# A change to a kernel

A Trainium2 kernel in raw Bass. Each change is traced through the code before it is run; then its result is given, and at the end why.

## The inputs

From the reference program:

~~~python
kernel_name = 'mk_flamingo_gated_d2_seqx_r4_36c070'
~~~

The reference program's inputs, by name, type and shape:

~~~text
x: float32 [8, 256, 512]
ctx_2048: float32 [8, 256, 512]
g_xattn: float32 [2]
g_ffn: float32 [2]
L0_ffn_w_gate_up: float32 [4096, 512]
L0_ffn_w_proj: float32 [512, 2048]
L1_xattn_q_w: float32 [512, 512]
L1_xattn_q_b: float32 [512]
L1_xattn_k_w: float32 [512, 512]
L1_xattn_k_b: float32 [512]
L1_xattn_v_w: float32 [512, 512]
L1_xattn_v_b: float32 [512]
L1_xattn_k_img_w: float32 [512, 512]
L1_xattn_k_img_b: float32 [512]
L1_xattn_v_img_w: float32 [512, 512]
L1_xattn_v_img_b: float32 [512]
L1_xattn_o_w: float32 [512, 512]
L1_xattn_o_b: float32 [512]
L1_xattn_norm_q_w: float32 [512]
L1_xattn_norm_k_w: float32 [512]
L1_xattn_norm_k_img_w: float32 [512]
L1_ffn_w_norm: float32 [512]
L1_ffn_w_gv: float32 [4096, 512]
L1_ffn_w_out: float32 [512, 2048]
~~~

## The kernel

This version passes the check below. Parts that the changes do not touch are left out, as marked.

~~~python
from collections import namedtuple
from contextlib import ExitStack
import concourse.bass as bass
from concourse import mybir
ALU = mybir.AluOpType
ACT = mybir.ActivationFunctionType
F32 = mybir.dt.float32
BF16 = mybir.dt.bfloat16
F16 = mybir.dt.float16
AX_X = mybir.AxisListType.X
P = 128
D = 512
KD = D // P
HID = 2048
KH = HID // P
NB = 8
# ... lines 17 to 19 left out
NH = 16
DH = D // NH
HH = NH // 2
NG = NH // 4
# ... lines 24 to 26 left out
W_COLS = KD * 2 * HID + KH * D
# ... lines 28 to 35 left out
ld_k0 ld_k1 ld_v0 ld_v1 st_kv0 st_kv1 st_out0 st_out1
# ... lines 37 to 42 left out
    d_st d_line d_hw d_xr d_tq d_q d_sv d_qt d_qtr d_g d_gu d_sg d_u d_so d_tu d_u16 d_ut d_utr d_utv d_y d_res
# ... lines 44 to 79 left out
    def turn(self, turn, orders):
        for bank, names in zip((4, 5, 6, 7), orders):
            for name in names.split():
                batch = turn - self.raised[name][3]
                if batch in range(NB) and (name, batch) not in self.at:
                    self.put(bank, name, batch)
# ... lines 86 to 111 left out
def build(nc, x, ctx, ctxT, gates, w0, w1, wkv, wqo, vec, wnorm, cols, cst, masks, selq, selc, out):
    with ExitStack() as stack:
# ... lines 114 to 148 left out
        bufC = area(below, [("wqo", (2, KD * D), F32), ("F", (TB, D), F32), ("xn", (TB, D), F32), ("PT", (8, 2 * S), F32), ("OT", (KD, S), F32),
                            ("UT", (KH * P,), BF16), ("U16", (HID,), BF16), ("q16", (TB, D), BF16), ("QQ", (TB, D), BF16), ("SG", (2, D), F32),
# ... lines 151 to 171 left out
                 Ring([banks[5]], [("sum1", s.a_sumr, 2, 1, 2)] + probs_of(1, 0) + [("sum0", s.a_sumr, 2, 0, late)] + probs_of(1, 2)),
                 Ring([banks[6]], kv[2] + probs_of(2, 0) + [("ot0", s.a_otr, 3, 1, 2), ("xt0", s.a_xtr, 2, 0, 0)] + probs_of(2, 2)),
                 Ring([banks[7]], kv[3] + probs_of(3, 0) + [("ot1", s.a_otr, 3, 2, 2), ("xt1", s.a_xtr, 2, 1, 0)] + probs_of(3, 2))]
        def staged(b, i):
            return bufA["tmp"][:, i, :] if 4 * b + i < TB else bufA["kv"][:, i % 2, :]
        def bank_of_kv(b, i):
            return {(0, 1): 5, (NB - 1, 3): 1}.get((b, i), (1, 1, 6, 7)[i])
        raised = {"mt": (s.c_mtr, 1, 0, 1)}
        for j in range(8):
            raised[f"g{j}"], raised[f"v{j}"] = (s.d_sg, 8, j, 3), (s.d_u, 8, j, 3)
        for g in range(NG):
            raised[f"w{g}"] = (s.c_pvr, 4, g, 1)
        for k in range(2):
            for name, sem, lag in (("kt", s.c_ktr, 0), ("pq", s.c_qn, 0), ("xt", s.c_xtr, -1), ("qt", s.d_qtr, 2), ("po", s.c_xo, 2), ("y", s.d_res, 3)):
                raised[f"{name}{k}"] = (sem, 2, k, lag)
            raised[f"tq{k}"] = (s.c_qtr, 4, 2 * k + 1, 0)
            for n in range(2):
                raised[f"ut{k}.{n}"] = (s.d_utr, 4, 2 * k + n, 3)
        for t in range(TB):
            raised[f"bx{t}"] = (s.b_xl, 2, t, 0)
        raised["bs"], raised["vb"] = (s.b_me, 1, 0, 0), (s.c_vor, 1, 0, 0)
        places = Places(raised)
        places.last = {4: (s.a_pvr, 2 * NB), 5: (s.a_otr, 3 * NB - 2), 6: (s.b_xy, 2 * NB - 1), 7: (s.b_xy, 2 * NB),
                       2: (s.b_sg, 8 * NB - 1), 3: (s.b_h, 8 * NB - 1)}
        for b in range(NB):
            if b:
                places.put(4, "bs", b - 1)
            if b + 1 < NB:
                places.put(4, "bx0", b + 1)
                places.put(5, "bx1", b + 1)
            if b == 2:
                places.put(5, "vb", 0)
        for name in ("xt", "pq", "kt"):
            places.put(4, name + "0", 0)
            places.put(5, name + "1", 0)
        for n, name, batch in ((2, "tq0", 0), (3, "tq1", 0), (5, "xt0", 1), (4, "xt1", 1), (5, "bs", NB - 1)):
            places.put(n, name, batch)
        places.turn(1, ("pq0 kt0 w0 xt0", "pq1 tq1 w1 xt1", "mt tq0 w2", "kt1 w3"))
        places.turn(2, ("pq0 po0 w0", "po1 w1 qt1", "pq1 kt0 tq1 w2", "kt1 mt tq0 qt0 w3"))
        places.turn(3, ("g0 v1 g3", "v0 po1 v3", "", ""))
        places.put(4, "xt0", 3)
        places.put(5, "xt1", 3)
# ... lines 214 to 220 stand in the diff
                + [(f"{what}{j}", b) for j in range(6) for what in "gv"] + [("qt0", c), ("qt1", c)]
# ... lines 222 to 228 stand in the diff
            n, sem, value = places.at[name, batch]
            return banks[n], sem, value
        def keys_of(f):
            return bufW["K"][:, f % 2 * TB:(f % 2 + 1) * TB, :] if f else bufC["K0"]
        def xt_half(f, what):
            return bufB["XT"][:, 2 * (f % 2) + what, :].rearrange("p (k s) -> p k s", k=KD)
        def hx(q, what):
            return bufB["HX"][:, 2 * (q % 3) + what, :]
        UT = {(d, t): bufC["UT"] for d in range(NB) for t in range(TB)}
        QQ = {d: bufC["QQ"] for d in range(NB)}
        for t in range(TB):
            UT[NB - 1, t] = bufC["PT"][:, 2 * t:2 * t + 2, :].rearrange("p a b -> p (a b)").bitcast(BF16)
        QQ[NB - 1] = bufC["PT"][:, 4, :].bitcast(BF16).rearrange("p (t d) -> p t d", t=TB)
        def xt_of(b, t):
            return X[:, (b * TB + t) * D:(b * TB + t + 1) * D]
        def sync_program(sp):
            def load_x(f):
                if f < NB:
                    sp.wait_ge((s.ld_x0, s.ld_x1)[f % 2], 16 * (f // 2))
                    sp.dma_start(X[:, f * TB * D:(f + 1) * TB * D].rearrange("p (t d) -> p t d", t=TB),
                                 x[f * TB:(f + 1) * TB, :, :].rearrange("t p d -> p t d")).then_inc((s.ld_x0, s.ld_x1)[f % 2], 16)
            def load_keys(f):
                if f < NB:
                    sp.wait_ge(s.a_st, max(0, 16 * (f - 1)))
                    sp.dma_start(bufA["KT"][:, f % 2 * KD:(f % 2 + 1) * KD, :], ctxT[:, f * KD * S:(f + 1) * KD * S]
                                 ).then_inc((s.ld_kt0, s.ld_kt1)[f % 2], 16)
            def load_values(f):
                if f < NB:
                    sp.wait_ge(s.a_pv, max(0, 2 * (f - 1)))
                    sp.dma_start(bufA["RV"][:, f % 2 * TB:(f % 2 + 1) * TB, :], ctx[f * TB:(f + 1) * TB, :, :].rearrange("t p d -> p t d")
                                 ).then_inc((s.ld_rv0, s.ld_rv1)[f % 2], 16)
            def load_w0(n):
                if n < 3 * NB:
                    sp.wait_ge(s.a_sg, max(0, n - 2))
                    sp.dma_start(scrA["raw0"][:, n % 3, :], w0[:, n * UNIT:(n + 1) * UNIT]
                                 ).then_inc((s.ld_w00, s.ld_w01, s.ld_w02)[n % 3], 16)
            def load_w1(n):
                if n < 3 * NB:
                    sp.wait_ge(s.a_abs, max(0, n - 1))
                    sp.dma_start(scrA["raw1"][:, n % 2, :], w1[:, n * UNIT:(n + 1) * UNIT]).then_inc((s.ld_w1a, s.ld_w1b)[n % 2], 16)
            def store_kv(b, i):
                n = 4 * b + i
# ... lines 271 to 328 left out
            for n in range(3 * NB):
# ... lines 330 to 335 left out
                sp.dma_start(bufB["raw"][:, n % 2, :], w1[:, n * UNIT:(n + 1) * UNIT]).then_inc((s.ld_w1a, s.ld_w1b)[n % 2], 16)
# ... lines 337 to 358 left out
        def tensor_program(pe):
# ... lines 360 to 386 left out
            def a_max_turn(turn, b, half):
                pe.wait_ge(*ringA[0].freed(f"mt{half}", turn))
# ... lines 389 to 448 left out
            def a_turn_out(turn, b):
                pe.wait_ge(s.a_pvr, 2 * b + 2)
                for t in range(TB):
                    pe.wait_ge(*ringA[6 + t].freed(f"ot{t}", turn))
                    turned(banks[6 + t], [bufA["OT"][:, g, t * P:(t + 1) * P] for g in range(NG)], keep["identf"]).then_inc(s.a_ot, 1)
# ... lines 454 to 580 left out
            def b_project(b, p):
# ... lines 582 to 585 left out
                for t in range(TB):
                    if p == 0:
                        pe.wait_ge(*((s.b_xy, 2 * b - 1 + t) if b else (s.a_otr, 3 * NB - 1 + t)))
                    for i in range(2):
                        m = 2 * p + i
                        for what in range(2):
                            mm = pe.matmul(banks[6 + t], hx(q, what)[:, i * S + t * P:i * S + (t + 1) * P], W0[:, UP_AT + m * D:UP_AT + (m + 1) * D],
                                           start=(m == 0 and what == 0), stop=(m == KH - 1 and what == 1))
# ... lines 594 to 643 left out
            def c_scores(b, g):
                QT, KT = (bufW[n][:, b % 2 * KD + g, :] for n in ("QT", "KT"))
                pe.wait_ge(s.c_qtr, 4 * b + 4)
                pe.wait_ge(s.c_ktr, 2 * b + 2)
                pe.wait_ge(s.c_scr, 4 * b + g)
                if b == 0:
                    pe.wait_ge(s.b_h, 8 * NB)
                pe.wait_ge(s.c_ex, 8 * b)
                for t in range(TB):
                    for j in range(4):
                        mm = pe.matmul(banks[j][:, t * S:(t + 1) * S], part(QT, j)[:, t * P:(t + 1) * P], part(KT, j),
                                       start=(t == 0), stop=(t == 1), skip_group_check=True)
                mm.then_inc(s.c_sc, 1)
            def c_max_turn(b):
                to, sem, value = bank_c("mt", b)
                pe.wait_ge(sem, value)
                pe.wait_ge(s.c_mhl, b + 1)
                for t in range(TB):
                    mm = pe.transpose(as16(to, BF16)[:, t * P:(t + 1) * P], bufC["MHL"][:, t, :], keep["identb"])
                mm.then_inc(s.c_mt, 1)
            def c_probs(b, g):
                QT, KT = (bufW[n][:, b % 2 * KD + g, :] for n in ("QT", "KT"))
                pe.wait_ge(s.c_mtr, b + 1)
                pe.wait_ge(s.c_scr, 4 * b + 4)
                for kb in range(TB):
                    for j in range(4):
                        pe.wait_ge(s.c_ex, 8 * b + max(0, 2 * (g - 1) + j // 2 + 1))
                        pe.matmul(banks[j][:, kb * S:(kb + 1) * S], part(KT, j)[:, kb * P:(kb + 1) * P], part(QT, j),
                                  start=(kb == 0), stop=False, skip_group_check=True)
                for kb in range(TB):
                    for j in range(4):
                        mm = pe.matmul(banks[j][:, kb * S:(kb + 1) * S], part(keep["selc"], j)[:, g, :], part(bufC["MT"], j),
                                       start=False, stop=True, skip_group_check=True)
                        if kb == 1:
                            mm.then_inc(s.c_st, 1)
            def c_weigh(b, g):
                to, sem, value = bank_c(f"w{g}", b)
                pe.wait_ge(sem, value)
                pe.wait_ge((s.ld_v0, s.ld_v1)[b % 2], 16 * (b // 2 + 1))
                pe.wait_ge(s.c_ex, 8 * b + 2 * g + 2)
                for what in range(2):
                    for kb in range(TB):
                        for j in range(4):
                            h = 4 * g + j
                            lhs = keep["ones"] if what else bufW["V"][:, b % 2 * TB + kb, h * DH:(h + 1) * DH]
                            mm = pe.matmul(part(to, j)[:, what * S:(what + 1) * S], lhs, bufC["PT"][:, h % 8, kb * S:(kb + 1) * S],
                                           start=(kb == 0), stop=True, skip_group_check=True)
                mm.then_inc(s.c_pv, 1)
            def d_value_gate(d, j):
                t, n = j // 4, j % 4
                pe.wait_ge(s.d_qtr, 2 * d + t + 1)
                for name, col, done in ((f"g{j}", HID + n * D, s.d_g), (f"v{j}", n * D, s.d_gu)):
                    to, sem, value = bank_c(name, d)
                    pe.wait_ge(sem, value)
                    for k in range(KD):
                        at = k * 2 * HID + col
                        mm = pe.matmul(to, QQ[d][:, t, k * P:(k + 1) * P], W1[:, at:at + D],
                                       start=(k == 0), stop=(k == KD - 1))
                    mm.then_inc(done, 1)
# ... lines 703 to 716 left out
            def d_out_product(d, t, first=0, end=KH):
                to, sem, value = bank_c(f"y{t}", d)
                pe.wait_ge(sem, value)
                for k in range(first, end):
                    if k == 0:
                        pe.wait_ge(s.d_utr, 4 * d + 2 * t + 1)
                    if k == KH // 2 and (d, t) == (NB - 1, 1):
                        pe.wait_ge(s.d_utv, 1)
                    elif k == KH // 2:
                        pe.wait_ge(s.d_utr, 4 * d + 2 * t + 2)
                    mm = pe.matmul(to, UT[d, t][:, k * P:(k + 1) * P], W1[:, UP_AT + k * D:UP_AT + (k + 1) * D],
                                   start=(k == 0), stop=(k == KH - 1))
                if end == KH:
                    mm.then_inc(s.d_y, 1)
# ... lines 731 to 766 left out
            c_scores(0, 0)
            b_project(NB - 1, 6)
            c_turn_x(1)
            c_scores(0, 1)
            b_project(NB - 1, 7)
            b_sum_squares(NB - 1)
            c_scores(0, 2)
            c_project_q(1, 0)
            c_scores(0, 3)
            c_project_q(1, 1)
            c_max_turn(0)
            c_turn_k(1)
            c_probs(0, 0)
            c_turn_q(1)
            c_probs(0, 1)
            c_weigh(0, 0)
            c_probs(0, 2)
            c_weigh(0, 1)
            c_probs(0, 3)
            c_weigh(0, 2)
            c_turn_x(2)
            c_weigh(0, 3)
            c_scores(1, 0)
            c_project_q(2, 0)
            c_scores(1, 1)
            c_project_q(2, 1)
            c_scores(1, 2)
            c_project_out(0, 0)
            c_turn_k(2)
            c_scores(1, 3)
            c_project_out(0, 1)
            c_max_turn(1)
            c_probs(1, 0)
            c_turn_q(2)
            c_probs(1, 1)
            c_weigh(1, 0)
            c_probs(1, 2)
            c_weigh(1, 1)
            c_probs(1, 3)
            c_weigh(1, 2)
            d_turn_q(0)
            c_weigh(1, 3)
            pe.wait_ge(s.b_w1, 3 * NB)
            for turn in range(3, NB):
                f, b, c, d = turn, turn - 1, turn - 2, turn - 3
                c_scores(b, 0)
                d_value_gate(d, 0)
                c_project_out(c, 0)
                d_value_gate(d, 1)
                c_scores(b, 1)
                c_project_out(c, 1)
                d_value_gate(d, 2)
                d_value_gate(d, 3)
                c_scores(b, 2)
                if turn == 3:
                    c_turn_x(3)
                c_turn_k(f)
                c_project_q(f, 0)
                d_value_gate(d, 4)
                d_value_gate(d, 5)
                c_scores(b, 3)
                c_project_q(f, 1)
                d_value_gate(d, 6)
                c_max_turn(b)
                d_value_gate(d, 7)
                c_probs(b, 0)
                c_turn_q(f)
                c_probs(b, 1)
                c_weigh(b, 0)
                d_turn_u(d, 0)
                c_probs(b, 2)
                c_weigh(b, 1)
                d_out_product(d, 0)
                d_turn_q(c)
                c_probs(b, 3)
                c_weigh(b, 2)
                d_turn_u(d, 1)
                if f + 1 < NB:
                    c_turn_x(f + 1)
                c_weigh(b, 3)
                d_out_product(d, 1)
            b, c, d = NB - 1, NB - 2, NB - 3
            c_scores(b, 0)
            d_value_gate(d, 0)
            c_project_out(c, 0)
            d_value_gate(d, 1)
            c_scores(b, 1)
            d_value_gate(d, 2)
# ... lines 855 to 869 stand in the diff
            c_weigh(b, 3)
            d_out_product(d, 0, KH // 2)
            c_project_out(b, 0)
            d_turn_u(d, 1)
            c_project_out(b, 1)
            d_turn_q(c)
            d_out_product(d, 1)
            for j in range(6):
                d_value_gate(c, j)
            d_turn_q(b)
            d_value_gate(c, 6)
            d_value_gate(c, 7)
            d_value_gate(b, 0)
            d_value_gate(b, 1)
            d_turn_u(c, 0)
            d_value_gate(b, 2)
            d_out_product(c, 0)
            d_value_gate(b, 3)
            d_turn_u(c, 1)
            d_value_gate(b, 4)
            d_value_gate(b, 5)
            d_out_product(c, 1, 0, KH // 2)
            d_turn_u(b, 0)
# ... lines 893 to 900 stand in the diff
                return act.activation(to, src, ACT.Copy)
            act.wait_ge(s.ld_gc, 32)
            act.activation(keep["tgate"], keep["gate"], ACT.Tanh).then_inc(s.gate, 1)
            def a_signs(b, u):
                n = 3 * b + u
                raw = scrA["raw0"][:, n % 3, :]
                act.wait_ge((s.ld_w00, s.ld_w01, s.ld_w02)[n % 3], 16 * (n // 3 + 1))
                act.wait_ge(s.a_r, max(0, n - 3))
                act.activation(scrA["a"][:, n % 4, :], raw, ACT.Abs).then_inc(s.a_ab, 1)
                act.activation(scrA["sg"][:, n % 4, :], raw, ACT.Sign).then_inc(s.a_sg, 1)
            def a_group_mean(b, u):
                n, first = 3 * b + u, 2
                act.wait_ge(s.a_r, max(0, n - 2))
                act.wait_ge(s.a_gs, n + 1)
                act.activation(scrA["s"][:, n % 3, :].rearrange("p (a b) -> p a b", a=2), bank[:, first:first + 2, :], ACT.Copy,
                               scale=1.0 / 64).then_inc(s.a_s, 1)
            def a_projected(b, i):
                n = 4 * b + i
                if n >= 2 * TB:
                    act.wait_ge((s.st_kv0, s.st_kv1)[n % 2], 16 * (n // 2))
                act.wait_ge(s.a_kv, n + 1)
                copy(staged(b, i), banks[bank_of_kv(b, i)]).then_inc(s.a_kvr, 1)
            def a_probs(b, g):
                for k, j in enumerate(by_bank):
                    h = 4 * g + j
                    act.wait_ge(s.a_sum, 2 * b + g // 2)
                    act.wait_ge(s.a_st, 16 * b + 4 * g + k + 1)
                    act.activation(bufA["PT"][:, h % 8, :], banks[4 + j][:, 0:TRI], ACT.Exp, scale=SCALE).then_inc(s.a_ex, 1)
            def a_weighed(b, half):
                act.wait_ge(s.a_ot, 3 * b)
                act.wait_ge(s.a_pv, 2 * b + half + 1)
                copy(bufA["OT"][:, 2 * half:2 * half + 2, :], banks[4].rearrange("p (a b) -> p a b", a=2)).then_inc(s.a_pvr, 1)
            def a_summed(b, half):
                act.wait_ge(s.a_ot, 3 * b)
                act.wait_ge(s.a_sum, 2 * b + half + 1)
                copy(scrA["SS"][:, half, :], banks[5][:, 0:S]).then_inc(s.a_sumr, 1)
            def a_queries(f, t):
                act.wait_ge(s.a_st, max(0, 16 * (f - 1)))
                act.wait_ge(s.a_xt, 2 * f + t + 1)
                copy(bufA["QT"][:, f % 2 * KD:(f % 2 + 1) * KD, t * P:(t + 1) * P], banks[6 + t].rearrange("p (a b) -> p a b", a=KD)
                     ).then_inc(s.a_xtr, 1)
            def a_abs_sum(b, u):
# ... lines 943 to 1055 left out
            def c_probs(b, g):
                for j in (0, 2):
                    h = 4 * g + j
                    act.wait_ge(s.c_pv, max(0, 4 * b + g - 1 if g >= 2 else 4 * (b - 1) + g + 3))
                    act.wait_ge(s.c_st, 16 * b + h + 2)
                    act.activation(bufC["PT"][:, h % 8:h % 8 + 2, :], bank[:, j:j + 2, :], ACT.Exp, scale=SCALE).then_inc(s.c_ex, 1)
# ... lines 1062 to 1069 left out
            def d_gate(d, j):
                t, n = j // 4, j % 4
                act.wait_ge(s.d_u, max(0, 8 * d + j - 1))
                act.wait_ge(s.d_sv, d + 1)
                act.wait_ge(s.d_g, 8 * d + j + 1)
                act.activation(bufC["SG"][:, n % 2, :], bank_c(f"g{j}", d)[0], ACT.Silu, scale=keep["sv"][:, d % 2, t:t + 1]).then_inc(s.d_sg, 1)
# ... lines 1076 to 1081 left out
            def d_round_u(d, t, n):
                half = bufW["u"][:, t, n * 1024:(n + 1) * 1024]
                act.wait_ge(s.d_so, 2 * d + t + 1)
                act.activation(half, half, ACT.Copy, bias=MAGIC, scale=keep["ss"][:, t, 5:6]).then_inc(s.d_tu, 1)
# ... lines 1086 to 1090 left out
            def both(what, d, t):
                what(d, t, 0)
                what(d, t, 1)
# ... lines 1094 to 1123 left out
            c_probs(0, 0)
            c_turn_q(1)
            c_probs(0, 1)
            c_probs(0, 2)
            c_probs(0, 3)
# ... lines 1129 to 1134 left out
            c_probs(1, 0)
            c_turn_q(2)
            c_probs(1, 1)
            c_probs(1, 2)
            c_probs(1, 3)
            d_turn_q(0)
            warm(ACT.Silu)
            for turn in range(3, NB):
                f, b, c, d = turn, turn - 1, turn - 2, turn - 3
                d_gate(d, 0)
                d_gate(d, 1)
                c_square_k(f, 0)
                c_square_k(f, 1)
                d_residual(d, 0)
                d_residual(d, 1)
                d_gate(d, 2)
                d_gate(d, 3)
                if turn == 3:
                    c_turn_x(3)
                c_turn_k(f)
                c_square_q(f, 0)
                d_gate(d, 4)
                both(d_round_u, d, 0)
                d_gate(d, 5)
                c_square_q(f, 1)
                d_gate(d, 6)
                d_gate(d, 7)
                warm(ACT.Exp)
                c_probs(b, 0)
                c_turn_q(f)
                c_probs(b, 1)
                both(d_turn_u, d, 0)
                c_probs(b, 2)
                both(d_round_u, d, 1)
                d_turn_q(c)
                c_probs(b, 3)
                both(d_turn_u, d, 1)
                if f + 1 < NB:
                    c_turn_x(f + 1)
                warm(ACT.Silu)
            b, c, d = NB - 1, NB - 2, NB - 3
            d_gate(d, 0)
# ... lines 1177 to 1186 stand in the diff
            c_probs(b, 1)
            both(d_turn_u, d, 0)
            c_probs(b, 2)
            c_probs(b, 3)
            warm(ACT.Silu)
            both(d_round_u, d, 1)
            both(d_turn_u, d, 1)
            d_residual(c, 0)
            d_residual(c, 1)
            d_turn_q(c)
            for j in range(6):
                d_gate(c, j)
            d_turn_q(b)
            both(d_round_u, c, 0)
            d_gate(c, 6)
            d_gate(c, 7)
            d_gate(b, 0)
            d_gate(b, 1)
            both(d_turn_u, c, 0)
            both(d_round_u, c, 1)
            d_gate(b, 2)
            d_residual(b, 0)
            d_gate(b, 3)
# ... lines 1210 to 1216 stand in the diff
            d_gate(b, 7)
            d_round_u(b, 1, 1)
            d_turn_u(b, 1, 0)
        def vector_program(v):
            own = Own(s.own)
            v.memset(bufA["MHL"].rearrange("p a b -> p (a b)"), 0.0)
            v.memset(keep["minus_half"], -0.5)
            v.memset(keep["ones"], 1.0).then_inc(s.const, 1)
            v.memset(bufA["count"].rearrange("p a b -> p (a b)"), 0.0)
            v.memset(keep["trip"], 0.0).then_inc(*own.up())
            v.wait_ge(*own.now())
            for n in range(2):
                v.memset(bufA["count"][:, n, n:n + 1], 1.0)
            for n in range(3):
                v.memset(keep["trip"][DH * n:DH * n + 1, :], 1.0)
            def stats(f, made, d=""):
                for t in range(TB):
                    bn = v.bn_stats(keep["stats" + d][:, t, :], xt_of(f, t))
                bn.then_inc(*own.up())
                v.wait_ge(*own.now())
                for t in range(TB):
                    bn = v.bn_aggr(keep["mv" + d][:, t, :], keep["stats" + d][:, t, :])
                bn.then_inc(*own.up())
                v.wait_ge(*own.now())
                v.tensor_scalar(keep["ve" + d], keep["mv" + d][:, :, 1], LN_EPS, None, ALU.add).then_inc(made, 1)
            def normed(f, t, xn, d=""):
                return v.tensor_scalar(xn[:, t, :], xt_of(f, t), keep["mv" + d][:, t, 0:1], keep["rstd" + d][:, t:t + 1],
                                       ALU.subtract, ALU.mult)
            def a_scores(b, g):
                NM = bufA["NM"][:, :, 8 * (g // 2):8 * (g // 2) + 8].rearrange("p t (j n) -> p t j n", n=2)
                v.wait_ge(s.a_sc, 4 * b + g + 1)
                for t in range(TB):
                    got = v.tensor_reduce(NM[:, t, :, g % 2], bank[:, 0:4, t * P:t * P + (t + 1) * P], AX_X, ALU.max, negate=True)
                got.then_inc(s.a_scr, 1)
            def a_max_parts(b, half):
                nm = bufA["NM"][:, :, 8 * half:8 * half + 8].rearrange("p t (j n) -> p t j n", n=2)
                hi, lo = (bufA["MHL"][:, 2 * half:2 * half + 2, :].rearrange("p t (j c) -> p t j c", c=DH)[:, :, :, 2 * n:2 * n + 2]
                          for n in range(2))
                v.wait_ge(s.a_scr, 4 * b + 2 * half + 2)
                v.wait_ge(s.a_mt, max(0, 2 * (b - 1) + half + 1))
                v.tensor_copy(hi, nm).then_inc(*own.up())
                v.wait_ge(*own.now())
# ... lines 1259 to 1427 left out
            for m, n in enumerate((KD * 2 * HID * P, KH * D * P)):
# ... lines 1429 to 1477 left out
            def c_scores(b, g):
                NM = bufC["NM"].rearrange("p t (j n) -> p t j n", n=NG)
                v.wait_ge(s.c_mhl, b)
                v.wait_ge(s.c_sc, 4 * b + g + 1)
                for t in range(TB):
                    got = v.tensor_reduce(NM[:, t, :, g], bank[:, 0:4, t * S:(t + 1) * S], AX_X, ALU.max, negate=True)
                got.then_inc(s.c_scr, 1)
            def c_max_parts(b):
                nm = bufC["NM"].rearrange("p t (j n) -> p t j n", n=NG)
                hi, lo = (bufC["MHL"].rearrange("p t (j c) -> p t j c", c=DH)[:, :, :, NG * n:NG * (n + 1)] for n in range(2))
# ... lines 1488 to 1492 left out
            def c_max_rows(b):
                v.wait_ge(s.c_st, 16 * b)
                v.wait_ge(s.c_mt, b + 1)
                v.tensor_copy(bufC["MT"], as16(bank_c("mt", b)[0], BF16)[:, 0:S]).then_inc(s.c_mtr, 1)
# ... lines 1497 to 1503 left out
            def c_weigh(b, g):
                to = bank_c(f"w{g}", b)[0]
                v.wait_ge(s.c_pv, 4 * b + g + 1)
                v.wait_ge(s.c_po, 2 * b)
                v.wait_ge(s.c_pvr, 4 * b + g)
                v.reciprocal(bufC["rec"], to[:, S:2 * S]).then_inc(*own.up())
                v.wait_ge(*own.now())
                v.tensor_tensor(bufC["OT"][:, g, :], to[:, 0:S], bufC["rec"], ALU.mult).then_inc(s.c_pvr, 1)
# ... lines 1512 to 1554 left out
                v.wait_ge(s.d_sg, max(0, 8 * (d - 1)))
                v.tensor_tensor(sc, sc, keep["ri"], ALU.mult).then_inc(*own.up())
                v.tensor_scalar(keep["sv"][:, d % 2, :], rs, keep["wscale"][:, 2:3], None, ALU.mult).then_inc(s.d_sv, 1)
                v.wait_ge(*own.now())
                for t in range(TB):
                    h = bufC["h"][:, t, :]
                    v.tensor_scalar(h, h, sc[:, t:t + 1], MAGIC, ALU.mult, ALU.add).then_inc(s.d_tq, 1)
                for t in range(TB):
                    v.wait_ge(s.d_tq, 2 * d + t + 1)
                    v.wait_ge(s.d_qt, max(0, 2 * (d - 1) + t + 1))
                    v.tensor_scalar(bufC["q16"][:, t, :], bufC["h"][:, t, :], MAGIC, 127.0, ALU.subtract, ALU.min).then_inc(s.d_q, 1)
            def d_value_gate(d, j):
                d_gated(d, j)
                d_largest(d, j)
            def d_gated(d, j):
                t, n = j // 4, j % 4
                v.wait_ge(s.d_sv, d + 1)
                v.wait_ge(s.d_gu, 8 * d + j + 1)
                v.wait_ge(s.d_sg, 8 * d + j + 1)
                v.scalar_tensor_tensor(out=bufW["u"][:, t, n * D:(n + 1) * D], in0=bank_c(f"v{j}", d)[0], scalar=keep["sv"][:, d % 2, t:t + 1],
                                       in1=bufC["SG"][:, n % 2, :], op0=ALU.mult, op1=ALU.mult).then_inc(s.d_u, 1)
            def d_largest(d, j):
                t, n = j // 4, j % 4
                apart = (d, t) == (NB - 1, 1) and n > 1
                if n % 2 or apart:
                    first, m = (n, n - 1) if apart else (n - 1, n // 2)
                    v.wait_ge(s.d_u, 8 * d + j + 1)
                    v.tensor_reduce(keep["um"][:, t, m:m + 1], bufW["u"][:, t, first * D:(n + 1) * D], AX_X, ALU.max, apply_absolute_value=True).then_inc(*own.up())
            def d_scale_u(d, t):
                am, sc, rs, so = ss[:, t, 4:5], ss[:, t, 5:6], ss[:, t, 6:7], keep["so"][:, d % 2, t:t + 1]
                parts = 3 if (d, t) == (NB - 1, 1) else 2
                v.wait_ge(*own.now())
                v.tensor_reduce(am, keep["um"][:, t, 0:parts], AX_X, ALU.max).then_inc(*own.up())
                v.wait_ge(*own.now())
                v.tensor_scalar(am, am, 1e-5, None, ALU.max).then_inc(*own.up())
                quantise_scale(am, sc, rs)
                v.tensor_scalar(so, rs, keep["wscale"][:, 3:4], keep["tgate"][:, 3:4], ALU.mult, ALU.mult).then_inc(s.d_so, 1)
            def d_integers16(d, t):
                for n in range(2):
                    v.wait_ge(s.d_tu, 4 * d + 2 * t + n + 1)
                    d_integers(d, t, n)
            def d_integers(d, t, n):
# ... lines 1597 to 1610 stand in the diff
            def d_store(d, t):
                v.wait_ge(s.d_y, 2 * d + t + 1)
                v.wait_ge(s.d_xr, 2 * d + t + 1)
                v.wait_ge(s.d_so, 2 * d + t + 1)
                v.scalar_tensor_tensor(out=xt_of(d, t), in0=bank_c(f"y{t}", d)[0], scalar=keep["so"][:, d % 2, t:t + 1], in1=xt_of(d, t),
                                       op0=ALU.mult, op1=ALU.add).then_inc(s.d_res, 1)
            def c_norm_x(f):
                v.wait_ge(s.c_xt, 2 * f)
                v.wait_ge(s.c_rstd, f + 1)
                for t in range(TB):
                    normed(f, t, bufC["xn"] if f else bufC["F"]).then_inc(s.c_xn, 1)
            def bias_rows(b):
                if b == 0:
                    v.wait_ge(s.ld_row, 16)
                    split_row(bufB["row"], bufB["left"], bufB["pos"][:, 0:D])
                if b == 1:
                    v.memset(bufB["left"], 1.0).then_inc(*own.up())
                    v.wait_ge(*own.now())
                    for k in range(KD):
                        got = v.tensor_scalar(vbs[:, k, :], vbs[:, k, :], keep["cols"][:, k:k + 1], None, ALU.mult)
                    got.then_inc(s.c_vb, 1)
                if b == 3:
                    v.wait_ge(s.c_vo, 1)
                    v.wait_ge(s.ld_row, 32)
                    v.tensor_tensor(bufB["row"], bank_c("vb", 0)[0], bufB["row"], ALU.add).then_inc(s.c_vor, 1)
                    v.wait_ge(s.c_vor, 1)
                    v.wait_ge(s.a_kb, TB * NB)
                    v.tensor_scalar(keep["row"], bufB["row"], keep["tgate"][:, 1:2], None, ALU.mult).then_inc(s.c_bias, 1)
            for b in range(NB):
                f, last = b + 1, b == NB - 1
                for p in range(8):
                    b_mult(b, p)
                    if p == 0 and b:
                        b_mean(b - 1)
                    if (b, p) == (0, 0):
                        a_reciprocals(NB - 1)
                    b_low(b, p)
                    if p:
                        b_add_square(b, p)
                    if p == 7:
                        b_fold(b)
                    if p == 0 and b:
# ... lines 1653 to 1686 left out
            c_scores(0, 0)
            c_scores(0, 1)
# ... lines 1689 to 1692 left out
            c_scores(0, 2)
            b_add_out(NB - 1, 0)
            b_add_out(NB - 1, 1)
            c_scores(0, 3)
# ... lines 1697 to 1700 left out
            c_weigh(0, 0)
            stats(2, s.c_ve)
            c_weigh(0, 1)
            c_norm_x(2)
            c_weigh(0, 2)
            c_weigh(0, 3)
            c_scores(1, 0)
            c_norm_k(2, 0)
            c_norm_k(2, 1)
            c_scores(1, 1)
            c_norm_q(2, 0)
            c_scores(1, 2)
            c_norm_q(2, 1)
            c_add_out(0, 0)
            c_scores(1, 3)
# ... lines 1716 to 1722 left out
            c_weigh(1, 0)
            d_inputs(0)
            c_weigh(1, 1)
            c_weigh(1, 2)
            c_weigh(1, 3)
            for turn in range(3, NB):
                f, b, c, d = turn, turn - 1, turn - 2, turn - 3
                c_scores(b, 0)
# ... lines 1731 to 1736 left out
                    c_norm_x(3)
                c_scores(b, 1)
                c_norm_k(f, 0)
                c_add_out(c, 1)
                c_norm_k(f, 1)
                d_value_gate(d, 2)
                v.wait_ge(s.c_xo, 2 * c + 2)
                d_spread(c)
                d_value_gate(d, 3)
                d_scale_u(d, 0)
                d_weighted(c)
                c_scores(b, 2)
                d_value_gate(d, 4)
                d_value_gate(d, 5)
                c_norm_q(f, 0)
                c_scores(b, 3)
                c_max_parts(b)
                d_value_gate(d, 6)
                c_max_rows(b)
                d_integers16(d, 0)
                c_norm_q(f, 1)
                d_value_gate(d, 7)
                d_scale_u(d, 1)
                d_peak(c)
                d_inputs(c)
                c_weigh(b, 0)
                if f + 1 < NB:
                    stats(f + 1, s.c_ve)
                c_weigh(b, 1)
                d_integers16(d, 1)
                d_store(d, 0)
                if f + 1 < NB:
                    c_norm_x(f + 1)
                c_weigh(b, 2)
                c_weigh(b, 3)
                d_store(d, 1)
            b, c, d = NB - 1, NB - 2, NB - 3
            c_scores(b, 0)
            d_value_gate(d, 0)
            c_add_out(c, 0)
            d_value_gate(d, 1)
            c_scores(b, 1)
            d_value_gate(d, 2)
            d_value_gate(d, 3)
            c_scores(b, 2)
            d_scale_u(d, 0)
            d_value_gate(d, 4)
            d_gated(d, 5)
            c_scores(b, 3)
            c_max_parts(b)
            d_largest(d, 5)
            d_gated(d, 6)
            c_max_rows(b)
            d_integers16(d, 0)
            d_value_gate(d, 7)
            c_add_out(c, 1)
            d_scale_u(d, 1)
            v.wait_ge(s.c_xo, 2 * c + 2)
            d_spread(c)
            c_weigh(b, 0)
            d_weighted(c)
            c_weigh(b, 1)
            d_peak(c)
            c_weigh(b, 2)
            c_weigh(b, 3)
            d_integers16(d, 1)
            d_inputs(c)
            d_store(d, 0)
            c_add_out(b, 0)
            c_add_out(b, 1)
            v.wait_ge(s.c_xo, 2 * b + 2)
            d_spread(b)
            d_weighted(b)
            d_peak(b)
            d_store(d, 1)
            d_value_gate(c, 0)
            d_inputs(b)
            d_value_gate(c, 1)
            d_value_gate(c, 2)
            d_value_gate(c, 3)
            d_scale_u(c, 0)
            d_value_gate(c, 4)
            d_value_gate(c, 5)
            d_integers16(c, 0)
            d_value_gate(c, 6)
            d_value_gate(c, 7)
            d_scale_u(c, 1)
            d_value_gate(b, 0)
            d_value_gate(b, 1)
            d_integers16(c, 1)
            d_value_gate(b, 2)
            d_value_gate(b, 3)
            d_store(c, 0)
            d_scale_u(b, 0)
            d_value_gate(b, 4)
            d_integers16(b, 0)
            d_value_gate(b, 5)
            d_value_gate(b, 6)
            d_value_gate(b, 7)
            d_scale_u(b, 1)
            d_last_integers(b, 1)
            d_store(b, 0)
            d_store(b, 1)
        def pool_program(pool):
            def inverse_root(to, src, n):
                return pool.tensor_tensor(to, src, keep["minus_half"][:, 0:n], ALU.pow)
            pool.wait_ge(s.const, 1)
            def a_add_bias(b, t):
                kv = staged(b, t)
                pool.wait_ge(s.ld_kb, 16)
                pool.wait_ge(s.a_kvr, 4 * b + t + 1)
                pool.tensor_tensor(kv, kv, keep["row"], ALU.add).then_inc(s.a_kb, 1)
            for f in range(NB):
                pool.wait_ge(s.a_ve, f + 1)
                inverse_root(keep["rstd"], keep["ve"], TB).then_inc(s.a_rstd, 1)
                a_add_bias(f, 0)
                a_add_bias(f, 1)
            def b_inverse(b):
                pool.wait_ge(s.b_me, b + 1)
                inverse_root(keep["yi"], keep["yv"], TB).then_inc(*own.up())
                pool.wait_ge(*own.now())
                pool.tensor_scalar(keep["yi"], keep["yi"], keep["tgate"][:, 2:3], None, ALU.mult).then_inc(s.b_inv, 1)
            def c_rstd(f):
                pool.wait_ge(s.c_ve, f + 1)
                inverse_root(keep["rstd"], keep["ve"], TB).then_inc(s.c_rstd, 1)
            def c_add_bias(f):
                pool.wait_ge(s.c_bias, 2)
                pool.wait_ge(s.c_xn, 2 * f + 2)
                for t in range(TB):
                    pool.tensor_tensor(xt_of(f, t), xt_of(f, t), keep["row"], ALU.add).then_inc(s.c_xb, 1)
            def root_of_mean(to, total, n):
                pool.tensor_scalar(to, total, 1.0 / D, 1e-6, ALU.mult, ALU.add).then_inc(*own.up())
                pool.wait_ge(*own.now())
                return inverse_root(to, to, n)
            def d_line(c):
                mean, var = keep["mvd"][:, :, 0], keep["mvd"][:, :, 1]
                r, ri, slope, shift = keep["rstdd"], keep["ri"], keep["slope"], keep["shift"]
                pool.wait_ge(s.d_st, c + 1)
                pool.wait_ge(s.d_tq, 2 * c)
                pool.wait_ge(s.d_xr, 2 * c)
                pool.tensor_scalar(r, var, LN_EPS, None, ALU.add).then_inc(*own.up())
# ... lines 1878 to 1942 left out
def arrays_of(inputs):
# ... lines 1944 to 1956 left out
    selc = np.zeros((P, NG, P), np.float32)
    for j in range(4):
        for g in range(NG):
            selc[DH * j + g, g] = selc[DH * j + NG + g, g] = 1.0
# ... lines 1961 to 1963 left out
    a = {
# ... lines 1965 to 1968 left out
        "w0": np.concatenate([on_parts(f["L0_ffn_w_gate_up"]), on_parts(f["L0_ffn_w_proj"])], axis=1),
        "w1": np.concatenate([on_parts(f["L1_ffn_w_gv"]), on_parts(f["L1_ffn_w_out"])], axis=1),
# ... lines 1971 to 1978 left out
        "selc": selc.reshape(P, NG * P),
# ... lines 1980 to 1992 left out
~~~

## The check

Each version is built for the chip and then run in the instruction-level simulator with its race detector on. The run must end, and the outputs must be finite and agree with the reference within bounds. A version can fail by a data race, a semaphore race, a deadlock, NaN or inf, wrong values, a read of memory that it has not written, or a refusal by the build. The simulator fills memory that was never written with NaN and refuses most reads of bytes that still belong to an earlier tile.

## Change 1, to the kernel above

~~~diff
--- before.py
+++ after.py
@@ -214,7 +214,7 @@
         for turn in range(3, NB):
             places.turn(turn, ("g0 v1 g3 pq0 v6 v7 ut0.0 y0 xt0", "v0 po1 v3 g4 v5 g7 tq1 w1 w2 w3", "po0 g2 kt0 v4 pq1 w0 qt1 ut1.1 y1",
                                "g1 v2 kt1 g5 g6 mt tq0 ut0.1 qt0 ut1.0 xt1"))
-        places.turn(NB, ("g0 v1 g3 v5 v7 w1 w3", "v0 v3 g6 g7 po1 ut0.0 y0", "po0 g2 g4 g5 mt ut0.1 w0", "g1 v2 v4 v6 w2"))
+        places.turn(NB, ("g0 v1 g3 v5 v7 w1 w3", "v0 v3 g6 g7 ut0.0 y0", "po0 g2 g4 g5 mt ut0.1", "g1 v2 v4 v6 po1 w0 w2"))
         places.last.update({n: (s.c_ex, 8 * NB) for n in range(4)})
         a, b, c = NB - 3, NB - 2, NB - 1
         ends = ([("po0", c), ("ut1.0", a), ("ut1.1", a), ("po1", c), ("qt0", b), ("qt1", b), ("y1", a)]
@@ -222,7 +222,7 @@
                 + [(f"{what}{j}", b) for j in (6, 7) for what in "gv"] + [("g0", c), ("v0", c), ("g1", c), ("v1", c)]
                 + [("ut0.0", b), ("ut0.1", b), ("g2", c), ("v2", c), ("y0", b), ("g3", c), ("v3", c), ("ut1.0", b), ("ut1.1", b), ("g4", c), ("v4", c)]
                 + [("g5", c), ("v5", c), ("y1", b), ("ut0.0", c), ("ut0.1", c), ("g6", c), ("v6", c), ("g7", c), ("v7", c)]
-                + [("y0", c), ("ut1.0", c), ("ut1.1", c), ("y1", c)])
+                + [("y0", c), ("y1", c), ("ut1.0", c), ("ut1.1", c), ("y1", c)])
         for k, (name, batch) in enumerate(ends):
             places.put((0, 1, 2, 3, 4, 6, 7, 5)[k % 8], name, batch)
         def bank_c(name, batch):
@@ -855,15 +855,17 @@
             d_value_gate(d, 3)
             c_scores(b, 2)
             d_value_gate(d, 4)
+            c_scores(b, 3)
             d_value_gate(d, 5)
-            c_scores(b, 3)
             d_value_gate(d, 6)
+            c_max_turn(b)
             d_value_gate(d, 7)
-            c_max_turn(b)
+            c_probs(b, 0)
             c_project_out(c, 1)
-            c_probs(b, 0)
+            c_probs(b, 1)
             d_turn_u(d, 0)
-            for g in range(1, NG):
+            c_weigh(b, 0)
+            for g in range(2, NG):
                 c_probs(b, g)
                 c_weigh(b, g - 1)
             d_out_product(d, 0, 0, KH // 2)
@@ -893,8 +895,9 @@
             d_value_gate(b, 6)
             d_value_gate(b, 7)
             d_out_product(c, 1, KH // 2)
-            d_out_product(b, 0)
+            d_out_product(b, 0, 0, KH - KD)
             d_turn_u(b, 1)
+            d_out_product(b, 0, KH - KD)
             d_out_product(b, 1)
         def scalar_program(act):
             def copy(to, src):
@@ -1177,10 +1180,9 @@
             d_gate(d, 1)
             d_residual(d, 0)
             d_residual(d, 1)
-            for j in range(2, 6):
+            for j in range(2, 7):
                 d_gate(d, j)
             both(d_round_u, d, 0)
-            d_gate(d, 6)
             d_gate(d, 7)
             warm(ACT.Exp)
             c_probs(b, 0)
@@ -1210,7 +1212,7 @@
             both(d_turn_u, c, 1)
             d_gate(b, 4)
             d_residual(b, 1)
-            both(d_round_u, b, 0)
+            d_round_u(b, 0, 1)
             d_gate(b, 5)
             both(d_turn_u, b, 0)
             d_gate(b, 6)
@@ -1597,14 +1599,18 @@
                 v.wait_ge(s.d_ut, 4 * d + 2 * t)
                 v.tensor_scalar(bufC["U16"][:, n * 1024:(n + 1) * 1024], bufW["u"][:, t, n * 1024:(n + 1) * 1024], MAGIC, 127.0,
                                 ALU.subtract, ALU.min).then_inc(s.d_u16, 1)
-            def d_last_integers(d, t):
+            def d_round_half(d, t):
                 half = bufW["u"][:, t, 0:1024]
                 v.wait_ge(s.d_so, 2 * d + t + 1)
                 v.tensor_scalar(half, half, ss[:, t, 5:6], MAGIC, ALU.mult, ALU.add).then_inc(*own.up())
+            def d_half_integers(d, t):
                 v.wait_ge(*own.now())
                 d_integers(d, t, 0)
-                v.wait_ge(s.d_tu, 4 * d + 2 * t + 1)
+                v.wait_ge(s.d_tu, 4 * d + t + 1)
                 d_integers(d, t, 1)
+            def d_last_integers(d, t):
+                d_round_half(d, t)
+                d_half_integers(d, t)
                 d_store(d - 1, 1)
                 v.wait_ge(s.d_ut, 4 * d + 2 * t + 2)
                 v.tensor_copy(UT[d, t][:, 1024:2048], as16(bank_c(f"ut{t}.1", d)[0], BF16)).then_inc(s.d_utv, 1)
~~~

### Trace

1. The hunks in order.
 - `places.turn(NB, ...)`: `po1` moves from bank 5 to bank 7, and `w0` from bank 6 to bank 7 behind it.
 - `ends`: an extra `("y1", c)` after `("y0", c)`, shifting the banks of the last entries.
 - PE tail for b=7, d=5: `c_scores(b, 3)`, `c_max_turn`, `c_probs(b, 0)` and `c_probs(b, 1)` come earlier, and `c_weigh(b, 0)` follows `d_turn_u(d, 0)`.
 - PE end: `d_out_product(b, 0)` is split at k=12 around `d_turn_u(b, 1)`.
 - ACT: `d_gate(d, 6)` goes ahead of `both(d_round_u, d, 0)`.
 - ACT: `both(d_round_u, b, 0)` becomes `d_round_u(b, 0, 1)`; this touches `d_tu` and `bufW["u"]`.
 - DVE: `d_last_integers` is split into `d_round_half` and `d_half_integers`, and its `d_tu` wait becomes `4 * d + t + 1`.

2. Bank order at turn 8. The lags give d=5, c=6, b=7. Bank 7 lists `g1 v2 v4 v6 po1 w0 w2`. PE issues gates 1, 2, 4 and 6, then `c_project_out(c, 1)`, then weigh 0 and weigh 2. Bank 4 `v5 v7 w1 w3`, bank 5 `g6 g7 ut0.0 y0` and bank 6 `g5 mt ut0.1` also agree with issue order. Does `w0` waiting for `po1`'s release close a circle? Its release is `c_xo` 14. DVE issues `c_add_out(c, 1)` before `c_weigh(b, 0)`, and `c_project_out(c, 1)` precedes `c_weigh(b, 0)` on PE. No circle appears there.

3. Banks in `ends`. The counts per printed line are 7, 14, 8, 11, 9 and now 5, so the last five have k=49..53. With `(0, 1, 2, 3, 4, 6, 7, 5)[k % 8]` they are y0 in bank 1, the first y1 in bank 2, ut1.0 in bank 3, ut1.1 in bank 4, and the second y1 in bank 6. The prior users are v5 (k=41), y1 of batch 6 (k=42), ut0.0 (k=43), ut0.1 (k=44) and g6 (k=45). Is a name placed twice harmful? The body of `put` is left out. `bank_c` reads `places.at[name, batch]`; if a later entry simply replaces the earlier one, y1 is in bank 6 behind `d_sg` 63, and the bank 2 entry is only a spacer. The printed lines show no refusal, so this remains a small unknown.

4. PE tail of turn 8. `c_probs(b, 1)` waits at most for `c_ex` 8·7+2=58, which ACT raises in `c_probs(b, 0)`. `d_turn_u(d, 0)` needs the integers of batch 5, tile 0; DVE makes them in `d_integers16(d, 0)` after `c_max_rows(b)`. PE has issued `c_max_turn(b)` by then. ACT's `c_probs(b, 2)` waits for `c_pv` 4·7+1=29, from weigh 0, and ACT's `both(d_turn_u, d, 0)` stands before it, just as PE's turn stands before weigh 0. These agree.

5. ACT order for d=5. `d_gate(d, 6)` waits for `d_u` 8·5+5=45, that is `d_gated(d, 5)`. On DVE that precedes `d_integers16(d, 0)`, which needs the rounding ACT now does after gate 6. DVE's `d_gated(d, 6)` also precedes the integers. The order closes.

6. Split product. `d_out_product(b, 0, 0, 12)` waits for `d_utr` 29 and, at k=8, 30. The second part takes k=12..15, with `stop` at k=15 and the `d_y` increment because `end == KH`. y0 has bank 1 and the turns have banks 3 and 4, so no other `start` in the printed placement clears bank 1's written bits in between. The Trainium skill's PSUM page confines that clearing to the bank written.

7. Count `d_tu`. Each `d_round_u` raises it by 1. Batches 0 to 4 in the loop raise 4 each, giving 20; batch 5 raises 4, giving 24; batch 6 raises 4, giving 28. For b=7, ACT now issues `d_round_u(b, 0, 1)`, giving 29, and at the end `d_round_u(b, 1, 1)`, giving 30. Formerly the totals were 30 and 31. `d_last_integers(b, 1)` waits for 4·7+1+1=30, which matches the new total.

8. Who rounds half 0 of u for (7, 0)? `d_round_half(d, t)` could do it on DVE, but the printed DVE calls are `d_scale_u(b, 0)`, `d_value_gate(b, 4)`, `d_integers16(b, 0)`, then gates 5, 6, 7, then `d_scale_u(b, 1)` and `d_last_integers(b, 1)`. No hunk reaches those lines; the diff ends at the helper definitions. `d_round_half` is therefore called only for t=1, from `d_last_integers`.

9. Run `d_integers16(7, 0)`: `v.wait_ge(s.d_tu, 4 * d + 2 * t + n + 1)`. For n=0 it asks for 29, which ACT's single rounding of half 1 supplies, though half 0 is unrounded. For n=1 it asks for 30. The 30th increment is `d_round_u(b, 1, 1)`.

10. Can that increment arrive? `d_round_u` does `act.wait_ge(s.d_so, 2 * d + t + 1)`, which is 16 for (7, 1). `d_so` 16 comes from `d_scale_u(b, 1)`, on DVE behind the blocked wait. ACT's order is also behind: after `d_round_u(b, 0, 1)` it has `both(d_turn_u, b, 0)`, which drains transposes of integers whose second half DVE has not made, and `d_gate(b, 7)`. DVE waits for ACT and ACT waits for DVE. The only printed increment of `d_tu` is the one in `d_round_u`, and the left-out ACT lines lie before the tail whose calls are printed.

11. Does something fail earlier? Half 0 read unrounded at n=0 would give wrong integers, but it cannot reach the end because n=1 never starts. Its read is ordered: u's half 0 was written by DVE gates 0 and 1, whose `d_u` waits in `d_largest` precede it. No race is found ahead of the block.

12. Ranking: the circle at `d_tu` ≥ 30 against `d_so` ≥ 16 holds on every schedule. The duplicate y1 placement is the only possible earlier stop, and nothing printed supports it. The unrounded half is masked by the stall. The forecast is a hang in the last batch, with DVE stopped in `d_integers16(7, 0)`.

Verdict before the run: it deadlocks (chance of passing: 3 in 100).

### Result

The version deadlocked.

~~~text
DeadlockException: Deadlock detected!
simulate(): machine quiescent with 22 timeline(s) still parked — deadlock:
  Core 0: DVE waits for ACT, ACT waits for PE, PE waits for DVE.
  Core 0: DVE is stuck at I-16744 (EventSemaphore, just before kernel.py:1600): s_d_tu (Sem233) is 29 and must be >= 30. ACT I-3307 (Activation, kernel.py:1088) would add 1, but comes 5 instructions after I-3297,
~~~

## Trying a fix

Steps 8 to 10 already name it: `d_integers16(7, 0)` on DVE is stuck with `d_tu` at 29, wanting 30, while ACT's next increment lies behind DVE. The repair must call `d_round_half(b, 0)` and `d_half_integers(b, 0)` there, supplying the dropped rounding.

~~~diff
--- before.py
+++ after.py
@@ -1835,6 +1835,7 @@
             d_store(c, 0)
             d_scale_u(b, 0)
+            d_round_half(b, 0)
             d_value_gate(b, 4)
-            d_integers16(b, 0)
+            d_half_integers(b, 0)
             d_value_gate(b, 5)
             d_value_gate(b, 6)
~~~

`d_half_integers(7, 0)` waits for `d_tu` 29, which ACT supplies before `both(d_turn_u, b, 0)`; 30 stays for t=1. DVE's `own` wait orders the new rounding before its read, and gate 4 raises no `own` count between them. The remaining risks are the duplicated `y1`, whose `put` is left out, and the final split product, neither exercised fully by the stalled run. Their printed waits and banks agree, so a pass is likely. Chance of passing: 90 in 100.

The patched version passed the check.

The run confirms the step's reading: with both helpers called for tile 0, the waits are met and the outputs agree. It also shows that the second `y1` placement and the product split at k=12 do no harm in this version, though no run tested either hunk alone. The patched version was not run on a chip. The patch cures the fault: the dropped rounding is done, no part of the change is given up, and no other place needs mending.

## Why change 1 failed

The rule is in the code: each `d_round_u` raises `d_tu` once, so a caller that drops one rounding call must have its waits recounted and the other engine given the work. Before the change `both(d_round_u, b, 0)` did both halves on the Scalar engine, ahead of the turns, and so matched the two waits in `d_integers16(b, 0)`. A chip would hang too; the Trainium skill's page on debugging hangs lists unsatisfiable semaphore waits as a cause (not run).

The trace in hindsight. Steps 7 to 10 decided it. Step 5 is false in "`d_u` 8·5+5=45, that is `d_gated(d, 5)`": the 45th increment is the one for j=4, and j=5 gives 46; the order still closes. Step 12 names "the circle at `d_tu` ≥ 30 against `d_so` ≥ 16"; in the run ACT is parked ahead of that rounding and waits for PE, so it never reaches the `d_so` wait. Step 10 had named the turn that stands in front. Step 3 rested on the left-out `put`; the build accepted the second y1, and the patched version keeps it. The unrounded half 0 of steps 8 and 11 is gone from the patched version.

To carry over. When half of a job moves from one engine to another, check that the receiving program calls the new helper, and recount every wait on the semaphore whose increments the first engine no longer makes.
